# A change to a kernel

A Trainium2 kernel in raw Bass. Each change is traced through the code before it is run; then its result is given, and at the end why.

## The inputs

From the reference program:

~~~python
kernel_name = 'mk_metaformer_d1_conv_nchw768_r4_69ce9d'
~~~

The reference program's inputs, by name, type and shape:

~~~text
x: float32 [8, 192, 16, 16]
L0_conv_Wq: float32 [192, 192]
L0_conv_Wk: float32 [192, 192]
L0_conv_Wv: float32 [192, 192]
L0_conv_Wb: float32 [192, 12]
L0_conv_Wo: float32 [192, 192]
L0_ffn_router_w: float32 [192, 8]
L0_ffn_w_gate: float32 [8, 192, 192]
L0_ffn_w_up: float32 [8, 192, 192]
L0_ffn_w_down: float32 [8, 192, 192]
L0_ffn_ws_gate: float32 [192, 768]
L0_ffn_ws_up: float32 [192, 768]
L0_ffn_ws_down: float32 [768, 192]
L0_ffn_sg_w: float32 [192, 1]
L0_ffn_sg_b: float32 [1]
~~~

## The kernel

This version passes the check below. Parts that the changes do not touch are left out, as marked.

~~~python
import concourse.bass as bass
from concourse import mybir
from contextlib import ExitStack
F32, F32R = mybir.dt.float32, mybir.dt.float32r
ALU = mybir.AluOpType
ACT = mybir.ActivationFunctionType
X = mybir.AxisListType.X
NB, C, L = 8, 192, 256
NH, D = 12, 16
T = 16
NC = L // T
P = 128
C0, C1 = P, C - P
BP, BR, HP, HX = 4, 2, 6, 2
G = HP * D
E, H, HS = 8, 192, 768
UN = E + HS // H
HID = UN * H
KT = HID // P
GRP = [(0, 4), (4, 8), (8, 12), (12, 16), (16, 18)]
NG = len(GRP)
RING = 4
NQK, NVB = 2 * C, C + NH
EARLY = 14
FIRST = 4
LN_EXP = "natural_log_exp_and_others"
def build(nc, x, Wq, Wk, Wv, Wb, Wo, router_w, w_gate, w_up, w_down, ws_gate, ws_up, ws_down, sg_w, sg_b, out):
    ctx = ExitStack()
    with ctx:
        def sb(name, shape, dtype=F32):
            return ctx.enter_context(nc.sbuf_tensor(name, shape, dtype))
        place = {}
        def fixed(name, shape, dtype):
            place[name] = -(-nc.sbuf_base // 32) * 32, shape
            ctx.enter_context(nc.sbuf_tensor(name + "_area", shape, F32))
            return nc.alloc_sbuf_tensor_at(name, shape, dtype, offset=place[name][0])
        def view(name):
            return nc.alloc_sbuf_tensor_at(name + "_unsplit", place[name][1], F32, offset=place[name][0])
        def sem(name):
            return ctx.enter_context(nc.semaphore(name))
        kq_dram = nc.dram_tensor("kq_scratch", [NC, 2, BP, HX, BR, T, G], F32, kind="Internal").ap()
        Whi0 = sb("Whi0", [C0, UN, 2 * H], F32R)
        Wlo0, W1 = fixed("Wlo0", [P, UN, 2 * H], F32R), fixed("W1", [P, UN, 2 * H], F32R)
        raw0, raw1 = view("Wlo0"), view("W1")
        xT0 = sb("xT0", [C0, NB, L])
# ... lines 46 to 60 left out
        rstd_1 = sb("rstd_1", [P, 1])
        h = sb("h", [P, C])
        hT0, hT1 = sb("hT0", [C0, P]), sb("hT1", [C1, P])
        zc = sb("zc", [P, NH])
        qk = sb("qk", [P, 2, HX, HP, D])
        sq = sb("sq", [P, 2, HX, HP, D])
        v = sb("v", [P, HP, HX, D])
        ss, ez, lns, inv = sb("ss", [P, 24]), sb("ez", [P, NH]), sb("lns", [P, 36]), sb("inv", [P, 36])
        ksc = sb("ksc", [P, HX, HP])
        kqn = sb("kqn", [P, 2, HX, G])
        vn = sb("vn", [P, HP, HX, D])
        vT = sb("vT", [P, 2, HP, BR, T])
        KB = sb("KB", [P, BR, T, HP, D])
        QB = sb("QB", [P, BR, T, HP, D])
        Pr = sb("Pr", [P, BR, T, HP, D + 1])
        SH = sb("SH", [P, T, BR, HP, D])
        PQ = sb("PQ", [P, T // 2 * BR * HP, D])
        oT = sb("oT", [P, HP, BR, T])
        otok = sb("otok", [P, C])
        oc0, oc1 = sb("oc0", [C0, P]), sb("oc1", [C1, P])
        st2, mv2 = sb("st2", [P, 6]), sb("mv2", [P, 2])
        ve2, rstd2, nmr2 = sb("ve2", [P, 1]), sb("rstd2", [P, 1]), sb("nmr2", [P, 1])
        h2 = sb("h2", [P, C])
        h2T = sb("h2T", [P, 2 * P])
        hiT, loT = sb("hiT", [P, 2, 2 * P], F32R), sb("loT", [P, 2, 2 * P], F32R)
        negmax, prob = sb("negmax", [P, 1]), sb("prob", [P, E + 1])
        gt, eq, rank = sb("gt", [P, E, E]), sb("eq", [P, E, E]), sb("rank", [P, E])
        sel, den, rden, coef = sb("sel", [P, E]), sb("den", [P, 2]), sb("rden", [P, 2]), sb("coef", [P, 1])
        gate = sb("gate", [P, 2, UN])
        sg, ug = sb("sg", [P, RING, H]), sb("ug", [P, RING, H])
        hid = sb("hid", [P, HID // 2])
        hidT = sb("hidT", [P, 2, 4, P])
        res = sb("res", [P, C])
        bank = [ctx.enter_context(nc.psum_tensor(f"bank{i}", [P, 512], F32)) for i in range(8)]
        bA, bU, bDn = bank[0], bank[2], bank[3]
        bQK = bFa = bank[1]
        TT = bU[:, 0:2 * BR * G].rearrange("p (i b h d) -> p i b h d", i=2, b=BR, h=HP)
        u = bU[:, 2 * BR * G:2 * BR * (G + HP)].rearrange("p (i b h) -> p i b h", i=2, b=BR)
        bUp, bHt = bank[4:6], bank[6:8]
        s_whi, s_wlo0, s_w1, s_clear = (sem(n) for n in (
            "weights_hi_ready", "weights_lo0_ready", "weights_1_ready", "zeros_ready"))
        s_split = sem("tokens_split")
        s_wp, s_wo, s_wr, s_wd = (sem(n) for n in ("wp_in", "wo_in", "wr_in", "wd_in"))
        s_wu = [sem("up_weights0_in"), sem("up_weights1_in")]
        s_x = [sem("x_first_in"), sem("x_rest_in")]
        s_const, s_zero, s_id, s_low = sem("consts_ready"), sem("state_zero"), sem("ident_ready"), sem("lower_ready")
        s_sgb = sem("sgb_ready")
        s_chain = sem("dve_chain")
        s_pool = sem("pool_chain")
        s_act = sem("act_chain")
        s_xs, s_xT, s_st1, s_rs1, s_nm1, s_h, s_xh = (sem(n) for n in (
            "xs_ready", "xT_ready", "stats1_ready", "rstd1_ready", "nmr1_ready", "h_ready", "xh_ready"))
        s_hTp, s_hT, s_qk, s_vb, s_z, s_qks, s_vs, s_sq, s_ss, s_inv = (sem(n) for n in (
            "hT_psum_ready", "hT_ready", "qk_ready", "vb_ready", "z_ready", "qk_silu_ready", "v_silu_ready",
            "squares_ready", "norms_ready", "inv_ready"))
        s_kn, s_qn, s_vn, s_vT, s_place = (sem(n) for n in (
            "k_normed", "q_normed", "v_normed", "vT_ready", "v_placed"))
        s_scr = sem("scratch_written")
        s_KB, s_QB = [sem("KB_half0_in"), sem("KB_half1_in")], [sem("QB_half0_in"), sem("QB_half1_in")]
        s_state, s_pq, s_oT = sem("states_ready"), sem("states_read"), sem("o_summed")
        s_otok, s_ocp, s_oc, s_y, s_st2, s_rs2, s_nm2, s_h2 = (sem(n) for n in (
            "o_by_token", "oc_psum_ready", "oc_ready", "y_ready", "stats2_ready", "rstd2_ready", "nmr2_ready", "h2_ready"))
        s_h2Tp, s_h2T, s_lg, s_nmx, s_pr, s_gate = (sem(n) for n in (
            "h2T_psum_ready", "h2T_ready", "logits_ready", "negmax_ready", "probs_ready", "gates_ready"))
        s_up, s_ug, s_hid = sem("up_ready"), sem("unit_copied"), sem("hidden_ready")
        s_ht, s_htc, s_dg = sem("hidT_psum_ready"), sem("hidT_ready"), sem("down_group_done")
        s_rs_1, s_x1 = sem("one_plus_rstd1_ready"), sem("x1_ready")
        s_res, s_outp, s_outc, s_out = sem("res_ready"), sem("outT_psum_ready"), sem("out_copied"), sem("out_written")
        block = ctx.enter_context(nc.Block())
        def chunks(eng, step):
            def stages(c):
                return dict(X=c + 3, A=c + 2, A2=c + 1, R=c, Fa=c - 1, Fb=c - 2, Fc=c - 3)
            def edge(c):
                step(c, c % 2, {k: n for k, n in stages(c).items() if 0 <= n < NC})
            for c in range(-3, 4):
                edge(c)
            with eng.Fori(0, 4) as k:
                for j in range(2):
                    c = eng.snap(k * 2 + (4 + j))
                    step(c, j, stages(c))
            for c in range(12, NC + 3):
                edge(c)
        def old(w, n):
            return not isinstance(n, int) or n >= 0
        free = [b[:, i * 2 * H:(i + 1) * 2 * H] for b, n in (
            (hid[:, :], 3), (sg[:, :, :].rearrange("p r h -> p (r h)"), 2), (ug[:, :, :].rearrange("p r h -> p (r h)"), 2),
            (hidT[:, :, :, :].rearrange("p a k t -> p (a k t)"), 2)) for i in range(n)]
        def turn_bank(g):
            return g % 2
        @block.sync
        def _(sp):
            def scratch(a):
                sp.wait_ge(s_kn, a + 1)
                sp.wait_ge(s_qn, a + 1)
                for t in range(2):
                    for bp in range(BP):
                        sp.dma_start(kq_dram[bass.ds(a, 1), t, bp].rearrange("z x b i g -> (b i) (z x) g"),
                                     kqn[32 * bp:32 * bp + 32, t]).then_inc(s_scr, 16)
            def spread(a):
                sp.wait_ge(s_scr, (a + 1) * 128)
                for half in range(2):
                    lo, hi = half * (T // 2), (half + 1) * (T // 2)
                    for t, B, arrived, read, n in ((0, KB, s_KB, s_state, 1), (1, QB, s_QB, s_pq, 2)):
                        if old(0, a if not isinstance(a, int) else a - 1):
                            sp.wait_ge(read, a * (2 * n) - n + n * half)
                        for br in range(BR):
                            sp.dma_start(B[:, br, lo:hi].rearrange("p i h d -> p (i h d)"),
                                         kq_dram[bass.ds(a, 1), t, :, :, br, lo:hi].rearrange("z b x i g -> (z b x) (i g)")
                                         .unsqueeze(1).to_broadcast([BP * HX, D, T // 2 * G])).then_inc(arrived[half], 16)
            def load_x(i, lo, hi):
                sp.dma_start(xT0[:, :, lo:hi], x[:, 0:C0, lo:hi].rearrange("b c l -> c b l")).then_inc(s_x[i], 16)
                sp.dma_start(xT1[:, :, lo:hi], x[:, C0:C, lo:hi].rearrange("b c l -> c b l")).then_inc(s_x[i], 16)
            def load_up(i, to, lo, hi):
                for half, we, ws in ((0, w_gate, ws_gate), (H, w_up, ws_up)):
                    sp.dma_start(to[:, 0:E, half:half + H], we[:, lo:hi, :].rearrange("e c h -> c e h")).then_inc(s_wu[i], 16)
                    sp.dma_start(to[:, E:UN, half:half + H], ws[lo:hi, :].rearrange("c (s h) -> c s h", h=H)).then_inc(s_wu[i], 16)
            def store(lo, hi):
                sp.dma_start(out[:, 0:C0, lo:hi].rearrange("b c l -> c b l"), xT0[:, :, lo:hi]).then_inc(s_out, 16)
                sp.dma_start(out[:, C0:C, lo:hi].rearrange("b c l -> c b l"), xT1[:, :, lo:hi]).then_inc(s_out, 16)
            def load():
                load_x(0, 0, FIRST * T)
# ... lines 182 to 194 left out
            def load_later():
                load_x(1, FIRST * T, L)
                load_up(1, raw1[0:C1], C0, C)
                load_up(1, raw1[C1:P], C0, C)
                ke = E * H // P
                sp.dma_start(Wd[:, 0:ke, :], w_down.rearrange("e h c -> (e h) c").rearrange("(k p) c -> p k c", p=P)).then_inc(s_wd, 16)
                sp.dma_start(Wd[:, ke:KT, :], ws_down.rearrange("(k p) c -> p k c", p=P)).then_inc(s_wd, 16)
            def step(c, par, on):
                if "A2" in on:
                    scratch(on["A2"])
                    spread(on["A2"])
                if isinstance(c, int) and c == -1:
                    load_later()
                if isinstance(c, int) and on.get("Fc") == EARLY:
                    sp.wait_ge(s_outc, EARLY)
                    store(0, EARLY * T)
# ... lines 211 to 216 left out
        def _(pe):
            mm, tr = nc.tensor.matmul, nc.tensor.transpose
            def project(dst, a0, a1, w0, w1):
                mm(dst, a0, w0, start=True, stop=False)
                return mm(dst, a1, w1, start=False, stop=True)
            def turn(b, src):
                tr(b[:, 0:P], src[:, 0:C0], ident[:, :])
                return tr(b[0:C1, P:2 * P], src[:, C0:C], ident[:, :])
            def A_x(a):
                pe.wait_ge(s_xs, a + 1)
                if old(0, a if not isinstance(a, int) else a - 1):
                    pe.wait_ge(s_z, a)
                    pe.wait_ge(s_vs, a)
                tr(bA[:, 0:C0], xs0[:, :, :].rearrange("c b t -> c (b t)"), ident[:, :])
                tr(bA[:, C0:C], xs1.rearrange("c b t -> c (b t)"), ident[C1:P, C1:P]).then_inc(s_xT, 1)
            def A_h(a):
                pe.wait_ge(s_xh, a + 1)
                turn(bA, h).then_inc(s_hTp, 1)
            def A_proj(a, first=False):
                if first:
                    pe.wait_ge(s_wp, 8 * 16)
                pe.wait_ge(s_hT, a + 1)
                if old(0, a if not isinstance(a, int) else a - 4):
                    pe.wait_ge(s_nmx, a - 3)
                    pe.wait_ge(s_pr, a - 3)
                project(bQK[:, 0:NQK], hT0[:, :], hT1[:, :], Wp0[:, 0:NQK], Wp1[:, 0:NQK]).then_inc(s_qk, 1)
                project(bA[:, 0:NVB], hT0[:, :], hT1[:, :], Wp0[:, NQK:], Wp1[:, NQK:]).then_inc(s_vb, 1)
            def Fa_o(f):
                pe.wait_ge(s_otok, f + 1)
                pe.wait_ge(s_qks, f + 4 if not isinstance(f, int) else min(f + 4, NC))
                turn(bFa, otok).then_inc(s_ocp, 1)
            def Fa_y(f, first):
                if first:
                    pe.wait_ge(s_wo, 32)
                pe.wait_ge(s_oc, f + 1)
                mm(bFa[:, 0:C], ident[:, :], xh[:, bass.ds(f, 1), :].rearrange("p z c -> p (z c)"), start=True, stop=False)
                mm(bFa[:, 0:C], oc0[:, :], Wo0[:, :], start=False, stop=False)
                mm(bFa[:, 0:C], oc1[:, :], Wo1[:, :], start=False, stop=True).then_inc(s_y, 1)
            def Fa_h(f):
                pe.wait_ge(s_h2, f + 1)
                tr(bFa[:, 0:P], h2[:, 0:C0], ident[:, :])
                tr(bFa[0:C1, P:2 * P], h2[:, C0:C], ident[:, :])
                mm(bFa[C1:P, P:2 * P], h2[:, C0:C], ident[:, :], start=True, stop=True).then_inc(s_h2Tp, 1)
            def Fa_logits(f, first):
                if first:
                    pe.wait_ge(s_wr, 80)
                pe.wait_ge(s_h2T, f + 1)
                project(bFa[:, 0:E + 1], h2T[:, 0:P], h2T[0:C1, P:2 * P], Wr0[:, :], Wr1[:, :]).then_inc(s_lg, 1)
            def Fb_up(f, fp, n, first):
                if first and n == 0:
                    pe.wait_ge(s_wlo0, UN)
                    pe.wait_ge(s_w1, UN)
                if n == 0:
                    pe.wait_ge(s_split, f + 1)
                if n >= 2 or not isinstance(f, int) or f >= 1:
                    pe.wait_ge(s_ug, f * UN + (n - 1))
                to = bUp[n % 2][:, 0:2 * H]
                mm(to, hiT[:, fp, 0:P], Whi0[:, n], start=True, stop=False)
                mm(to, hiT[:, fp, 0:P], Wlo0[:, n], start=False, stop=False)
                mm(to, loT[:, fp, 0:P], Whi0[:, n], start=False, stop=False)
                mm(to, hiT[:, fp, P:2 * P], W1[:, n], start=False, stop=False)
                mm(to, loT[:, fp, P:2 * P], W1[:, n], start=False, stop=True).then_inc(s_up, 1)
            def Fb_turn(f, g):
                lo, hi = GRP[g]
                pe.wait_ge(s_hid, f * UN + -(-hi * P // H))
                if g >= 2:
                    pe.wait_ge(s_htc, f * NG + (g - 1))
                elif g == 0 and (not isinstance(f, int) or f >= 1):
                    pe.wait_ge(s_htc, f * NG)
                for k in range(lo, hi):
                    last = tr(bHt[turn_bank(g)][:, (k - lo) * P:(k - lo + 1) * P], hid[:, k % (KT // 2) * P:(k % (KT // 2) + 1) * P],
                              ident[:, :])
                last.then_inc(s_ht, 1)
            def Fb_down(f, fp, g, first):
                lo, hi = GRP[g]
                if first and g == 0:
                    pe.wait_ge(s_wd, 32)
                pe.wait_ge(s_htc, f * NG + (g + 1))
                if g == 0 and (not isinstance(f, int) or f >= 1):
                    pe.wait_ge(s_outc, f)
                if g == 0:
                    pe.wait_ge(s_x1, f + 1)
                    mm(bDn[:, 0:C], ident[:, :], xh[:, bass.ds(f, 1), :].rearrange("p z c -> p (z c)"), start=True, stop=False)
                for k in range(lo, hi):
                    last = mm(bDn[:, 0:C], hidT[:, turn_bank(g), k - lo, :], Wd[:, k, :], start=False, stop=(k == KT - 1))
                last.then_inc(s_dg, 1)
            def Fc_out(f):
                pe.wait_ge(s_res, f + 1)
                turn(bDn, res).then_inc(s_outp, 1)
            def step(c, par, on):
                X_, A, Fa, Fb, Fc = (on.get(k) for k in ("X", "A", "Fa", "Fb", "Fc"))
                first = isinstance(c, int)
                def do(n, fn, *args):
                    if n is not None:
                        fn(n, *args)
                def up(*ns):
                    for n in ns:
                        do(Fb, Fb_up, par, n, first and Fb == 0)
                def ht(g):
                    do(Fb, Fb_turn, g)
                def dn(g):
                    do(Fb, Fb_down, par, g, first and Fb == 0)
                do(A, A_h)
                do(Fc, Fc_out)
                up(0, 1)
                do(A, A_proj, first and A == 0)
                up(2, 3)
                do(Fa, Fa_o)
                up(4)
                do(Fa, Fa_y, first and Fa == 0)
                ht(0)
                up(5, 6)
                dn(0)
                do(Fa, Fa_h)
                ht(1)
                up(7)
                do(X_, A_x)
                do(Fa, Fa_logits, first and Fa == 0)
                up(8)
                dn(1)
                ht(2)
                up(9, 10, 11)
                ht(3)
                dn(2)
                ht(4)
                dn(3)
                dn(4)
            pe.wait_ge(s_id, 2)
            chunks(pe, step)
        @block.scalar
        def _(act):
            f = nc.scalar.activation
            n = [0]
            def chained(ins):
                n[0] += 1
                ins.then_inc(s_act, 1)
                act.wait_ge(s_act, n[0])
            def A_xs(a):
                if old(0, a if not isinstance(a, int) else a - 1):
                    act.wait_ge(s_xT, a)
                if isinstance(a, int) and a == FIRST:
                    act.wait_ge(s_x[1], 32)
                at = a * T
                f(xs0[:, :, :], xT0[:, :, bass.ds(at, T)], ACT.Copy)
                f(xs1, xT1[:, :, bass.ds(at, T)], ACT.Copy).then_inc(s_xs, 1)
            def A_h(a):
                act.wait_ge(s_nm1, a + 1)
                f(h[:, :], bA[:, 0:C], ACT.Identity, scale=rstd1[:, 0:1], bias=nmr1[:, 0:1]).then_inc(s_h, 1)
                act.wait_ge(s_rs_1, a + 1)
                f(xh[:, bass.ds(a, 1), :].rearrange("p z c -> p (z c)"), bA[:, 0:C], ACT.Identity, scale=rstd_1[:, 0:1],
                  bias=nmr1[:, 0:1]).then_inc(s_xh, 1)
            def A_hT(a):
                act.wait_ge(s_hTp, a + 1)
                f(hT0[:, :], bA[:, 0:P], ACT.Copy)
                f(hT1[:, :], bA[0:C1, P:2 * P], ACT.Copy).then_inc(s_hT, 1)
            def A_silu(a):
                act.wait_ge(s_qk, a + 1)
# ... lines 374 to 377 left out
                f(qk[:, 0], bQK[:, 0:C].rearrange("p (h x d) -> p x h d", h=HP, x=HX), ACT.Silu)
                f(qk[:, 1], bQK[:, C:2 * C].rearrange("p (h x d) -> p x h d", h=HP, x=HX), ACT.Silu).then_inc(s_qks, 1)
                act.wait_ge(s_vb, a + 1)
                act.wait_ge(s_z, a + 1)
                if old(0, a if not isinstance(a, int) else a - 1):
                    act.wait_ge(s_vn, a)
                f(v[:, :, :, :].rearrange("p h x d -> p (h x d)"), bA[:, 0:C], ACT.Silu).then_inc(s_vs, 1)
                act.wait_ge(s_qks, a + 1)
                f(sq[:, :, :, :, :].rearrange("p t x h d -> p (t x h d)"), qk[:, :, :, :, :].rearrange("p t x h d -> p (t x h d)"),
                  ACT.Square).then_inc(s_sq, 1)
            def A_inv(a):
# ... lines 389 to 396 left out
                if old(0, a if not isinstance(a, int) else a - 1):
                    act.wait_ge(s_kn, a)
                    act.wait_ge(s_qn, a)
                    act.wait_ge(s_vn, a)
                f(inv[:, :], lns[:, :], ACT.Exp, scale=-0.5).then_inc(s_inv, 1)
            def place(a, par, half):
                if half == 0:
                    act.wait_ge(s_vT, a + 1)
                if old(0, a if not isinstance(a, int) else a - 1):
                    act.wait_ge(s_state, a * 2 - 1 + half)
                lo = half * (T // 2)
                f(Pr[:, :, lo:lo + T // 2, :, D], vT[:, par, :, :, lo:lo + T // 2].rearrange("p h b i -> p b i h"),
                  ACT.Copy, scale=-1.0).then_inc(s_place, 1)
            def Fa_oc(q):
                act.wait_ge(s_ocp, q + 1)
                f(oc0[:, :], bFa[:, 0:P], ACT.Copy)
                f(oc1[:, :], bFa[0:C1, P:2 * P], ACT.Copy).then_inc(s_oc, 1)
            def Fa_x1(q):
                act.wait_ge(s_st2, q + 1)
                f(xh[:, bass.ds(q, 1), :].rearrange("p z c -> p (z c)"), bFa[:, 0:C], ACT.Copy).then_inc(s_x1, 1)
            def Fa_h(q):
                act.wait_ge(s_nm2, q + 1)
                if old(0, q if not isinstance(q, int) else q - 1):
                    act.wait_ge(s_h2Tp, q)
                f(h2[:, :], bFa[:, 0:C], ACT.Identity, scale=rstd2[:, 0:1],
                  bias=nmr2[:, 0:1]).then_inc(s_h2, 1)
            def Fa_hT(q, fp):
                act.wait_ge(s_h2Tp, q + 1)
                if old(0, q if not isinstance(q, int) else q - 1):
                    act.wait_ge(s_split, q)
                if old(0, q if not isinstance(q, int) else q - 2):
                    act.wait_ge(s_up, q * UN - UN)
                f(h2T[:, :], bFa[:, 0:2 * P], ACT.Copy)
                f(hiT[:, fp], bFa[:, 0:2 * P], ACT.Copy).then_inc(s_h2T, 1)
            def Fa_exp(q):
                act.wait_ge(s_nmx, q + 1)
                if old(0, q if not isinstance(q, int) else q - 1):
                    act.wait_ge(s_gate, q)
                f(prob[:, 0:E], bFa[:, 0:E], ACT.Exp, bias=negmax[:, 0:1])
                f(prob[:, E:E + 1], bFa[:, E:E + 1], ACT.Exp, scale=-1.0, bias=neg_sgb[:, 0:1]).then_inc(s_pr, 1)
            def weights_hi0(m):
                if m == 0:
                    act.wait_ge(s_wu[0], 4 * 16)
                f(Whi0[:, m], raw0[:, m], ACT.Copy).then_inc(s_whi, 1)
            def weights_hi1(m):
                if m == 0:
                    act.wait_ge(s_wu[1], 8 * 16)
                    act.wait_ge(s_clear, len(free))
                if m >= len(free):
                    act.wait_ge(s_w1, m - len(free) + 1)
                f(free[m % len(free)][C1:P].bitcast(F32R), raw1[C1:P, m], ACT.Copy).then_inc(s_whi, 1)
            def unit(q, fp, m):
                act.wait_ge(s_up, q * UN + (m + 1))
                if m >= RING or not isinstance(q, int) or q >= 1:
                    act.wait_ge(s_hid, q * UN + (m + 1 - RING))
                if m == 0:
                    act.wait_ge(s_gate, q + 1)
                f(sg[:, m % RING], bUp[m % 2][:, 0:H], ACT.Silu)
                f(ug[:, m % RING], bUp[m % 2][:, H:2 * H], ACT.Copy, scale=gate[:, fp, m:m + 1]).then_inc(s_ug, 1)
            def hidden(q, g):
                lo, hi = GRP[g]
                act.wait_ge(s_ht, q * NG + (g + 1))
                if g >= 2:
                    act.wait_ge(s_dg, q * NG + (g - 1))
                elif g == 0 and (not isinstance(q, int) or q >= 1):
                    act.wait_ge(s_dg, q * NG)
                w = (hi - lo) * P
                f(hidT[:, turn_bank(g)].rearrange("p k t -> p (k t)")[:, 0:w], bHt[turn_bank(g)][:, 0:w], ACT.Copy).then_inc(s_htc, 1)
            def Fc_res(q):
                act.wait_ge(s_dg, q * NG + NG)
                if old(0, q if not isinstance(q, int) else q - 1):
                    act.wait_ge(s_outp, q)
                f(res[:, :], bDn[:, 0:C], ACT.Copy).then_inc(s_res, 1)
            def Fc_out(q):
                act.wait_ge(s_outp, q + 1)
                at = q * T
                f(xT0[:, :, bass.ds(at, T)], bDn[:, 0:P].rearrange("c (b t) -> c b t", b=NB), ACT.Copy)
                f(xT1[:, :, bass.ds(at, T)], bDn[0:C1, P:2 * P].rearrange("c (b t) -> c b t", b=NB), ACT.Copy).then_inc(s_outc, 1)
            def step(c, par, on):
                X_, A, A2, R, Fa, Fb, Fc = (on.get(k) for k in ("X", "A", "A2", "R", "Fa", "Fb", "Fc"))
                if n[0]:
                    act.sem_clear(s_act)
                    n[0] = 0
                def do(q, fn, *args):
                    if q is not None:
                        fn(q, *args)
                def units(*ms):
                    for m in ms:
                        do(Fb, unit, par, m)
                        if isinstance(c, int) and c == 1:
                            weights_hi1(m)
                def hT(g):
                    do(Fb, hidden, g)
                do(A, A_h)
                do(Fc, Fc_res)
                do(R, place, par, 1)
                units(0)
                do(A, A_hT)
                units(1)
                do(A, A_silu)
                units(2)
                do(X_, A_xs)
                do(Fa, Fa_oc)
                units(3)
                do(Fc, Fc_out)
                units(4)
                hT(0)
                units(5)
                do(Fa, Fa_x1)
                units(6)
                do(Fa, Fa_h)
                do(A2, place, 1 - par, 0)
                do(Fa, Fa_hT, 1 - par)
                hT(1)
                units(7)
                do(A, A_inv)
                if isinstance(c, int) and Fa == 0:
                    act.wait_ge(s_sgb, 1)
                do(Fa, Fa_exp)
                units(8)
                hT(2)
                units(9, 10, 11)
                hT(3)
                hT(4)
                if isinstance(c, int) and c == -1:
                    for m in range(UN):
                        weights_hi0(m)
# ... lines 524 to 528 left out
        def _(pool):
            tt = nc.gpsimd.tensor_tensor
            n = [0]
            def chained(ins):
                n[0] += 1
                ins.then_inc(s_pool, 1)
                pool.wait_ge(s_pool, n[0])
            def rstd(a, ready, mv, ve, out_, eps, done, used):
                pool.wait_ge(ready, a + 1)
                if old(0, a if not isinstance(a, int) else a - 1):
                    pool.wait_ge(used, a)
                chained(tt(ve[:, :], mv[:, 1:2], eps[:, :], ALU.add))
                tt(out_[:, :], ve[:, :], neg_half[:, :], ALU.pow).then_inc(done, 1)
            def A_rstd(a):
                rstd(a, s_st1, mv1, ve1, rstd1, eps6, s_rs1, s_h)
                pool.wait_ge(s_rs1, a + 1)
                if old(0, a if not isinstance(a, int) else a - 1):
                    pool.wait_ge(s_xh, a)
                tt(rstd_1[:, :], rstd1[:, :], one[:, :], ALU.add).then_inc(s_rs_1, 1)
            def A_norm(a):
                pool.wait_ge(s_inv, a + 1)
                if old(0, a if not isinstance(a, int) else a - 1):
                    pool.wait_ge(s_scr, a * 128)
                    pool.wait_ge(s_vT, a)
                tt(kqn[:, 1].rearrange("p x (h d) -> p (x h) d", d=D), qk[:, 0].rearrange("p x h d -> p (x h) d"),
                   inv[:, 0:12].unsqueeze(2).to_broadcast([P, NH, D]), ALU.mult).then_inc(s_qn, 1)
                pool.wait_ge(s_vs, a + 1)
                tt(vn[:, :, :, :].rearrange("p h x d -> p (h x) d"), v[:, :, :, :].rearrange("p h x d -> p (h x) d"),
                   inv[:, 24:36].unsqueeze(2).to_broadcast([P, NH, D]), ALU.mult).then_inc(s_vn, 1)
            def products(c, half, part):
                if part == 0:
# ... lines 560 to 565 left out
                tt(PQ[:, at * BR * HP:(at + n) * BR * HP].rearrange("p (i b h) d -> p i b (h d)", i=n, b=BR),
                   SH[:, lo:lo + n].rearrange("p i b h d -> p i b (h d)"),
                   QB[:, :, lo:lo + n].rearrange("p b i h d -> p i b (h d)"), ALU.mult).then_inc(s_pq, 1)
                if part == 1:
                    pool.wait_ge(s_pq, c * 4 + (2 * half + 2))
            def sums(c, half, w):
                chained(tt(PQ[:, :, 0:w], PQ[:, :, 0:w], PQ[:, :, w:2 * w], ALU.add))
            def rest(c, half):
                lo = half * (T // 2)
                sums(c, half, 4)
                sums(c, half, 2)
                if half == 0 and old(0, c if not isinstance(c, int) else c - 1):
                    pool.wait_ge(s_otok, c)
                s = PQ[:, :, 0:2].rearrange("p (i b h) d -> p i b h d", i=T // 2, b=BR)
                tt(oT[:, :, :, lo:lo + T // 2].rearrange("p h b i -> p i b h"), s[:, :, :, :, 0], s[:, :, :, :, 1],
                   ALU.add).then_inc(s_oT, 1)
            def weights_lo0(m):
                pool.wait_ge(s_whi, m + 1)
                tt(Wlo0[:, m], raw0[:, m], Whi0[:, m].bitcast(F32), ALU.subtract).then_inc(s_wlo0, 1)
            def weights_1(m):
                pool.wait_ge(s_whi, UN + m + 1)
                tt(W1[:, m], raw1[:, m], free[m % len(free)], ALU.subtract).then_inc(s_w1, 1)
            def split(q, fp):
                pool.wait_ge(s_h2T, q + 1)
                tt(loT[:, fp], h2T[:, :], hiT[:, fp].bitcast(F32), ALU.subtract).then_inc(s_split, 1)
            def hidden(q, m):
                pool.wait_ge(s_ug, q * UN + (m + 1))
                if m >= UN // 2 or not isinstance(q, int) or q >= 1:
                    last = ((m - UN // 2) % UN + 1) * H - 1
                    g = [lo * P <= last < hi * P for lo, hi in GRP].index(True)
                    pool.wait_ge(s_ht, q * NG + (g + 1 - (0 if m >= UN // 2 else NG)))
                r = m % (UN // 2)
                tt(hid[:, r * H:(r + 1) * H], sg[:, m % RING], ug[:, m % RING], ALU.mult).then_inc(s_hid, 1)
            def step(c, par, on):
                X_, A2, R, Fa, Fb = (on.get(k) for k in ("X", "A2", "R", "Fa", "Fb"))
                Fo = None if isinstance(c, int) and c == NC else Fa
                if n[0]:
                    pool.sem_clear(s_pool)
                    n[0] = 0
                def do(q, fn, *args):
                    if q is not None:
                        fn(q, *args)
                def units(*ms):
                    for m in ms:
                        do(Fb, hidden, m)
                        if isinstance(c, int) and c == 1:
                            weights_1(m)
                do(A2, A_norm)
                do(Fo, products, 1, 0)
                do(Fo, products, 1, 1)
                do(Fo, sums, 1, 8)
                do(Fo, rest, 1)
                units(0, 1, 2, 3, 4)
                do(Fa, rstd, s_st2, mv2, ve2, rstd2, eps5, s_rs2, s_h2)
                units(5)
                do(R, products, 0, 0)
                do(R, products, 0, 1)
                do(Fa, split, 1 - par)
                units(6, 7)
                do(R, sums, 0, 8)
                do(X_, A_rstd)
                units(8, 9, 10)
                do(R, rest, 0)
                units(11)
                if isinstance(c, int) and c == -1:
                    for m in range(UN):
                        weights_lo0(m)
# ... lines 633 to 648 left out
        def _(dve):
            tt, ts = nc.vector.tensor_tensor, nc.vector.tensor_scalar
            n = [0]
            def count(ins):
                n[0] += 1
                ins.then_inc(s_chain, 1)
                return s_chain, n[0]
            def stats(src, st, mv, done):
                dve.wait_ge(*count(nc.vector.bn_stats(st[:, :], src)))
                nc.vector.bn_aggr(mv[:, :], st[:, :]).then_inc(done, 1)
            def A_stats(a):
                dve.wait_ge(s_xT, a + 1)
                if old(0, a if not isinstance(a, int) else a - 1):
                    dve.wait_ge(s_rs1, a)
                    dve.wait_ge(s_nm1, a)
                stats(bA[:, 0:C], st1, mv1, s_st1)
            def nmr(a, mv, rs, out_, rs_ready, used, done):
                dve.wait_ge(rs_ready, a + 1)
                if old(0, a if not isinstance(a, int) else a - 1):
                    dve.wait_ge(used, a)
                nc.vector.scalar_tensor_tensor(out=out_[:, :], in0=mv[:, 0:1], scalar=-1.0, in1=rs[:, :], op0=ALU.mult,
                                               op1=ALU.mult).then_inc(done, 1)
            def A_z(a):
                dve.wait_ge(s_vb, a + 1)
                if old(0, a if not isinstance(a, int) else a - 1):
                    dve.wait_ge(s_inv, a)
                ts(zc[:, :], bA[:, C:C + NH], -40.0, None, ALU.max).then_inc(s_z, 1)
            def A_ss(a):
                dve.wait_ge(s_sq, a + 1)
                if old(0, a if not isinstance(a, int) else a - 1):
                    dve.wait_ge(s_inv, a)
                nc.vector.tensor_reduce(ss[:, :], sq[:, :, :, :, :].rearrange("p t x h d -> p (t x h) d"), X, ALU.add).then_inc(s_ss, 1)
            def A_kn(a):
                dve.wait_ge(s_inv, a + 1)
                if old(0, a if not isinstance(a, int) else a - 1):
                    dve.wait_ge(s_scr, a * 128)
                w = count(tt(ksc[:, :, :], inv[:, 12:24].rearrange("p (x h) -> p x h", x=HX),
                             inv[:, 24:36].rearrange("p (h x) -> p x h", x=HX), ALU.mult))
                dve.wait_ge(*w)
                tt(kqn[:, 0].rearrange("p x (h d) -> p (x h) d", d=D), qk[:, 1].rearrange("p x h d -> p (x h) d"),
                   ksc[:, :, :].rearrange("p x h -> p (x h)").unsqueeze(2).to_broadcast([P, NH, D]), ALU.mult).then_inc(s_kn, 1)
            def A_vT(a, par):
                dve.wait_ge(s_vn, a + 1)
                if old(0, a if not isinstance(a, int) else a - 2):
                    dve.wait_ge(s_place, a * 2 - 2)
                nc.vector.transpose(vT[:, par].rearrange("p h b i -> p (h b i)"), vn[:, :, :, :].rearrange("p h x d -> p (h x d)")).then_inc(s_vT, 1)
            def Fa_otok(q):
                dve.wait_ge(s_oT, q * 2 + 2)
                if old(0, q if not isinstance(q, int) else q - 1):
                    dve.wait_ge(s_ocp, q)
                nc.vector.transpose(otok[:, :], oT[:, :, :, :].rearrange("p h b i -> p (h b i)")).then_inc(s_otok, 1)
            def last_out():
                dve.wait_ge(s_QB[1], NC * 32)
                dve.wait_ge(s_oT, 2 * NC - 1)
                w = count(tt(PQ[:, :, :].rearrange("p (i b h) d -> p i b (h d)", i=T // 2, b=BR),
                             SH[:, T // 2:T].rearrange("p i b h d -> p i b (h d)"),
                             QB[:, :, T // 2:T].rearrange("p b i h d -> p i b (h d)"), ALU.mult))
                for n in (8, 4, 2):
                    dve.wait_ge(*w)
                    w = count(tt(PQ[:, :, 0:n], PQ[:, :, 0:n], PQ[:, :, n:2 * n], ALU.add))
                dve.wait_ge(*w)
                two = PQ[:, :, 0:2].rearrange("p (i b h) d -> p i b h d", i=T // 2, b=BR)
                tt(oT[:, :, :, T // 2:T].rearrange("p h b i -> p i b h"), two[:, :, :, :, 0], two[:, :, :, :, 1],
                   ALU.add).then_inc(s_oT, 1)
            def Fa_stats(q):
                dve.wait_ge(s_y, q + 1)
                if old(0, q if not isinstance(q, int) else q - 1):
                    dve.wait_ge(s_rs2, q)
                    dve.wait_ge(s_nm2, q)
                stats(bFa[:, 0:C], st2, mv2, s_st2)
            def Fa_max(q):
                dve.wait_ge(s_lg, q + 1)
                nc.vector.tensor_reduce(negmax[:, :], bFa[:, 0:E], X, ALU.max, negate=True).then_inc(s_nmx, 1)
            def Fa_gates(q, fp):
                pe_, po = prob[:, 0:E].unsqueeze(2).to_broadcast([P, E, E]), prob[:, 0:E].unsqueeze(1).to_broadcast([P, E, E])
                w = {}
                def rank1():
                    dve.wait_ge(s_pr, q + 1)
                    if old(0, q if not isinstance(q, int) else q - 2):
                        dve.wait_ge(s_ug, q * UN - UN)
                    w["dif"] = count(tt(gt[:, :, :], po, pe_, ALU.subtract))
                    count(ts(den[:, 1:2], prob[:, E:E + 1], 1.0, None, ALU.add))
                def rank2():
                    dve.wait_ge(*w["dif"])
                    w["eq"] = count(nc.vector.scalar_tensor_tensor(out=eq[:, :, :], in0=gt[:, :, :], scalar=0.0, in1=lower[:, :, :],
                                                                   op0=ALU.is_equal, op1=ALU.mult))
                def rank3():
                    dve.wait_ge(*w["eq"])
                    w["gt"] = count(nc.vector.scalar_tensor_tensor(out=gt[:, :, :], in0=gt[:, :, :], scalar=0.0, in1=eq[:, :, :],
                                                                   op0=ALU.is_gt, op1=ALU.add))
                def rank4():
                    dve.wait_ge(*w["gt"])
                    w["rank"] = count(nc.vector.tensor_reduce(rank[:, :], gt[:, :, :], X, ALU.add))
                def pick():
                    dve.wait_ge(*w["rank"])
                    w["sel"] = count(nc.vector.scalar_tensor_tensor(out=sel[:, :], in0=rank[:, :], scalar=2.0, in1=prob[:, 0:E],
                                                                    op0=ALU.is_lt, op1=ALU.mult))
                def total():
                    dve.wait_ge(*w["sel"])
                    w["den"] = count(nc.vector.tensor_reduce(den[:, 0:1], sel[:, :], X, ALU.add))
                def recip():
                    dve.wait_ge(*w["den"])
                    w["rden"] = count(nc.vector.reciprocal(rden[:, :], den[:, :]))
                def coefs():
                    dve.wait_ge(*w["rden"])
                    w["om"] = count(ts(coef[:, :], rden[:, 1:2], -1.0, 1.0, ALU.mult, ALU.add))
                    count(ts(gate[:, fp, E:UN], one[:, 0:1].to_broadcast([P, UN - E]), rden[:, 1:2], None, ALU.mult))
                def coef2():
                    dve.wait_ge(*w["om"])
                    w["co"] = count(tt(coef[:, :], coef[:, :], rden[:, 0:1], ALU.mult))
                def last():
                    dve.wait_ge(*w["co"])
                    ts(gate[:, fp, 0:E], sel[:, :], coef[:, 0:1], None, ALU.mult).then_inc(s_gate, 1)
                return [rank1, rank2, rank3, rank4, pick, total, recip, coefs, coef2, last]
            def negate_sgb():
                dve.wait_ge(s_wr, 80)
                ts(neg_sgb[:, :], sgb[:, :], -1.0, None, ALU.mult).then_inc(s_sgb, 1)
            def step(c, par, on):
                X_, A, A2, R, Fa, Fb, Fc = (on.get(k) for k in ("X", "A", "A2", "R", "Fa", "Fb", "Fc"))
                gates = Fa_gates(Fa, 1 - par) if Fa is not None else []
                def others(done):
                    def after(n, q, fn, *args):
                        if done == n and q is not None:
                            fn(q, *args)
                    if done == 0 and isinstance(c, int) and c == NC:
                        last_out()
                    after(16, A2, A_kn)
                    after(22, A2, A_vT, 1 - par)
                    after(24, A, A_z)
                    after(26, Fa, Fa_otok)
                    after(34, Fa, Fa_stats)
                    after(39, Fa, nmr, mv2, rstd2, nmr2, s_rs2, s_h2, s_nm2)
                    after(41, A, A_ss)
                    after(48, X_, A_stats)
                    after(50, Fa, Fa_max)
                    if 0 <= done - 54 < len(gates):
                        gates[done - 54]()
                    if done == 63 and isinstance(c, int) and c == 0:
                        negate_sgb()
                    after(64, X_, nmr, mv1, rstd1, nmr1, s_rs1, s_xh, s_nm1)
                if R is None:
                    for k in range(4 * T):
                        others(k)
                if R is not None:
# ... lines 793 to 801 left out
                        def each(fn, waits):
                            got = []
                            for br in range(BR):
                                if waits[br] is not None:
                                    dve.wait_ge(*waits[br])
                                got.append(fn(br))
                            return got
# ... lines 809 to 815 left out
                        def grow(br):
                            ins = tt(SH[:, i, br], prev[:, br], TT[:, i % 2, br], ALU.add)
                            if i % (T // 2) == T // 2 - 1 and br == BR - 1:
                                ins.then_inc(s_state, 1)
                                return s_state, c * 2 + (i // (T // 2) + 1)
                            return count(ins)
# ... lines 822 to 835 left out
_INS = ['x', 'L0_conv_Wq', 'L0_conv_Wk', 'L0_conv_Wv', 'L0_conv_Wb', 'L0_conv_Wo', 'L0_ffn_router_w', 'L0_ffn_w_gate',
        'L0_ffn_w_up', 'L0_ffn_w_down', 'L0_ffn_ws_gate', 'L0_ffn_ws_up', 'L0_ffn_ws_down', 'L0_ffn_sg_w', 'L0_ffn_sg_b']
def kernel(**inputs):
# ... lines 839 to 844 left out
    for name in _INS:
# ... lines 846 to 849 left out
        args.append(nc.dram_tensor(f"in_{name}_dram", a.shape, _mybir.dt.from_np(a.dtype), kind="ExternalInput").ap())
    o = nc.dram_tensor("out_0_dram", (NB, C, L), _mybir.dt.float32, kind="ExternalOutput").ap()
# ... lines 852 to 855 left out
~~~

## The check

Each version is built for the chip and then run in the instruction-level simulator with its race detector on. The run must end, and the outputs must be finite and agree with the reference within bounds. A version can fail by a data race, a semaphore race, a deadlock, NaN or inf, wrong values, a read of memory that it has not written, or a refusal by the build. The simulator fills memory that was never written with NaN and refuses most reads of bytes that still belong to an earlier tile.

## Change 1, to the kernel above

~~~diff
--- before.py
+++ after.py
@@ -23,6 +23,7 @@
 NQK, NVB = 2 * C, C + NH
 EARLY = 14
 FIRST = 4
+HIDDEN_AT = (5, 9, 20, 24, 29, 33, 38, 44, 52, 55, 58, 61)
 LN_EXP = "natural_log_exp_and_others"
 def build(nc, x, Wq, Wk, Wv, Wb, Wo, router_w, w_gate, w_up, w_down, ws_gate, ws_up, ws_down, sg_w, sg_b, out):
     ctx = ExitStack()
@@ -73,6 +74,8 @@
         KB = sb("KB", [P, BR, T, HP, D])
         QB = sb("QB", [P, BR, T, HP, D])
         Pr = sb("Pr", [P, BR, T, HP, D + 1])
+        u = sb("u", [P, 2, BR, HP])
+        TT = sb("TT", [P, 2, BR, HP, D])
         SH = sb("SH", [P, T, BR, HP, D])
         PQ = sb("PQ", [P, T // 2 * BR * HP, D])
         oT = sb("oT", [P, HP, BR, T])
@@ -87,16 +90,14 @@
         gt, eq, rank = sb("gt", [P, E, E]), sb("eq", [P, E, E]), sb("rank", [P, E])
         sel, den, rden, coef = sb("sel", [P, E]), sb("den", [P, 2]), sb("rden", [P, 2]), sb("coef", [P, 1])
         gate = sb("gate", [P, 2, UN])
-        sg, ug = sb("sg", [P, RING, H]), sb("ug", [P, RING, H])
+        sg = sb("sg", [P, RING, H])
         hid = sb("hid", [P, HID // 2])
         hidT = sb("hidT", [P, 2, 4, P])
         res = sb("res", [P, C])
         bank = [ctx.enter_context(nc.psum_tensor(f"bank{i}", [P, 512], F32)) for i in range(8)]
-        bA, bU, bDn = bank[0], bank[2], bank[3]
+        bA, bDn = bank[0], bank[2]
         bQK = bFa = bank[1]
-        TT = bU[:, 0:2 * BR * G].rearrange("p (i b h d) -> p i b h d", i=2, b=BR, h=HP)
-        u = bU[:, 2 * BR * G:2 * BR * (G + HP)].rearrange("p (i b h) -> p i b h", i=2, b=BR)
-        bUp, bHt = bank[4:6], bank[6:8]
+        bUp, bHt = bank[3:6], bank[6:8]
         s_whi, s_wlo0, s_w1, s_clear = (sem(n) for n in (
             "weights_hi_ready", "weights_lo0_ready", "weights_1_ready", "zeros_ready"))
         s_split = sem("tokens_split")
@@ -122,7 +123,7 @@
             "o_by_token", "oc_psum_ready", "oc_ready", "y_ready", "stats2_ready", "rstd2_ready", "nmr2_ready", "h2_ready"))
         s_h2Tp, s_h2T, s_lg, s_nmx, s_pr, s_gate = (sem(n) for n in (
             "h2T_psum_ready", "h2T_ready", "logits_ready", "negmax_ready", "probs_ready", "gates_ready"))
-        s_up, s_ug, s_hid = sem("up_ready"), sem("unit_copied"), sem("hidden_ready")
+        s_up, s_sg, s_hid = sem("up_ready"), sem("unit_silu_ready"), sem("hidden_ready")
         s_ht, s_htc, s_dg = sem("hidT_psum_ready"), sem("hidT_ready"), sem("down_group_done")
         s_rs_1, s_x1 = sem("one_plus_rstd1_ready"), sem("x1_ready")
         s_res, s_outp, s_outc, s_out = sem("res_ready"), sem("outT_psum_ready"), sem("out_copied"), sem("out_written")
@@ -143,7 +144,7 @@
         def old(w, n):
             return not isinstance(n, int) or n >= 0
         free = [b[:, i * 2 * H:(i + 1) * 2 * H] for b, n in (
-            (hid[:, :], 3), (sg[:, :, :].rearrange("p r h -> p (r h)"), 2), (ug[:, :, :].rearrange("p r h -> p (r h)"), 2),
+            (hid[:, :], 3), (sg[:, :, :].rearrange("p r h -> p (r h)"), 2),
             (hidT[:, :, :, :].rearrange("p a k t -> p (a k t)"), 2)) for i in range(n)]
         def turn_bank(g):
             return g % 2
@@ -268,9 +269,9 @@
                     pe.wait_ge(s_w1, UN)
                 if n == 0:
                     pe.wait_ge(s_split, f + 1)
-                if n >= 2 or not isinstance(f, int) or f >= 1:
-                    pe.wait_ge(s_ug, f * UN + (n - 1))
-                to = bUp[n % 2][:, 0:2 * H]
+                if n >= 3 or not isinstance(f, int) or f >= 1:
+                    pe.wait_ge(s_hid, f * UN + (n - 2))
+                to = bUp[n % 3][:, 0:2 * H]
                 mm(to, hiT[:, fp, 0:P], Whi0[:, n], start=True, stop=False)
                 mm(to, hiT[:, fp, 0:P], Wlo0[:, n], start=False, stop=False)
                 mm(to, loT[:, fp, 0:P], Whi0[:, n], start=False, stop=False)
@@ -449,10 +450,7 @@
                 act.wait_ge(s_up, q * UN + (m + 1))
                 if m >= RING or not isinstance(q, int) or q >= 1:
                     act.wait_ge(s_hid, q * UN + (m + 1 - RING))
-                if m == 0:
-                    act.wait_ge(s_gate, q + 1)
-                f(sg[:, m % RING], bUp[m % 2][:, 0:H], ACT.Silu)
-                f(ug[:, m % RING], bUp[m % 2][:, H:2 * H], ACT.Copy, scale=gate[:, fp, m:m + 1]).then_inc(s_ug, 1)
+                f(sg[:, m % RING], bUp[m % 3][:, 0:H], ACT.Silu).then_inc(s_sg, 1)
             def hidden(q, g):
                 lo, hi = GRP[g]
                 act.wait_ge(s_ht, q * NG + (g + 1))
@@ -588,14 +586,6 @@
             def split(q, fp):
                 pool.wait_ge(s_h2T, q + 1)
                 tt(loT[:, fp], h2T[:, :], hiT[:, fp].bitcast(F32), ALU.subtract).then_inc(s_split, 1)
-            def hidden(q, m):
-                pool.wait_ge(s_ug, q * UN + (m + 1))
-                if m >= UN // 2 or not isinstance(q, int) or q >= 1:
-                    last = ((m - UN // 2) % UN + 1) * H - 1
-                    g = [lo * P <= last < hi * P for lo, hi in GRP].index(True)
-                    pool.wait_ge(s_ht, q * NG + (g + 1 - (0 if m >= UN // 2 else NG)))
-                r = m % (UN // 2)
-                tt(hid[:, r * H:(r + 1) * H], sg[:, m % RING], ug[:, m % RING], ALU.mult).then_inc(s_hid, 1)
             def step(c, par, on):
                 X_, A2, R, Fa, Fb = (on.get(k) for k in ("X", "A2", "R", "Fa", "Fb"))
                 Fo = None if isinstance(c, int) and c == NC else Fa
@@ -607,7 +597,6 @@
                         fn(q, *args)
                 def units(*ms):
                     for m in ms:
-                        do(Fb, hidden, m)
                         if isinstance(c, int) and c == 1:
                             weights_1(m)
                 do(A2, A_norm)
@@ -725,7 +714,7 @@
                 def rank1():
                     dve.wait_ge(s_pr, q + 1)
                     if old(0, q if not isinstance(q, int) else q - 2):
-                        dve.wait_ge(s_ug, q * UN - UN)
+                        dve.wait_ge(s_hid, q * UN - UN)
                     w["dif"] = count(tt(gt[:, :, :], po, pe_, ALU.subtract))
                     count(ts(den[:, 1:2], prob[:, E:E + 1], 1.0, None, ALU.add))
                 def rank2():
@@ -760,6 +749,17 @@
                     dve.wait_ge(*w["co"])
                     ts(gate[:, fp, 0:E], sel[:, :], coef[:, 0:1], None, ALU.mult).then_inc(s_gate, 1)
                 return [rank1, rank2, rank3, rank4, pick, total, recip, coefs, coef2, last]
+            def hidden(q, fp, m):
+                if m == 0:
+                    dve.wait_ge(s_gate, q + 1)
+                dve.wait_ge(s_sg, q * UN + (m + 1))
+                if m >= UN // 2 or not isinstance(q, int) or q >= 1:
+                    last = ((m - UN // 2) % UN + 1) * H - 1
+                    g = [lo * P <= last < hi * P for lo, hi in GRP].index(True)
+                    dve.wait_ge(s_ht, q * NG + (g + 1 - (0 if m >= UN // 2 else NG)))
+                r = m % (UN // 2)
+                nc.vector.scalar_tensor_tensor(out=hid[:, r * H:(r + 1) * H], in0=bUp[m % 3][:, H:2 * H], scalar=gate[:, fp, m:m + 1],
+                                               in1=sg[:, m % RING], op0=ALU.mult, op1=ALU.mult).then_inc(s_hid, 1)
             def negate_sgb():
                 dve.wait_ge(s_wr, 80)
                 ts(neg_sgb[:, :], sgb[:, :], -1.0, None, ALU.mult).then_inc(s_sgb, 1)
@@ -772,9 +772,11 @@
                             fn(q, *args)
                     if done == 0 and isinstance(c, int) and c == NC:
                         last_out()
+                    if done in HIDDEN_AT:
+                        after(done, Fb, hidden, par, HIDDEN_AT.index(done))
                     after(16, A2, A_kn)
                     after(22, A2, A_vT, 1 - par)
-                    after(24, A, A_z)
+                    after(14, A, A_z)
                     after(26, Fa, Fa_otok)
                     after(34, Fa, Fa_stats)
                     after(39, Fa, nmr, mv2, rstd2, nmr2, s_rs2, s_h2, s_nm2)
~~~

### Trace

1. Hunks in order.
- `HIDDEN_AT = (5, 9, 20, 24, 29, 33, 38, 44, 52, 55, 58, 61)` is new: twelve slots for units 0 to 11.
- `u` and `TT` become SBUF tensors instead of views of `bU` in PSUM.
- `ug` is removed; `free` drops its two areas, from nine to seven.
- `bDn` moves to bank 2; `bUp` becomes banks 3 to 5; `bHt` stays 6 and 7.
- `s_ug` becomes `s_sg`.
- `Fb_up` waits on `s_hid` and indexes `n % 3`.
- ScalarE `unit` drops the gate wait and the `ug` copy, and increments `s_sg`.
- GpSimd `hidden` is removed; a VectorE `hidden` replaces it, reading `bUp`, `gate` and `sg`.
- `rank1` waits on `s_hid` instead of `s_ug`.
- `others` calls `hidden` at the listed slots, and `A_z` moves from 24 to 14.

2. Space. `u` adds 2·2·6·4 = 96 B and `TT` adds 2·2·6·16·4 = 1536 B per partition; `ug` gave back 4·192·4 = 3072 B. Net use shrinks by 1440 B; the total cannot be formed because lines 46 to 60 are left out. Eight banks are still allocated, each with one role: 0, 1, 2, 3 to 5, 6 to 7. `TT` and `u` keep their shapes; the lines that write them are partly left out.

3. Does the smaller `free` list break the weight split? ScalarE `weights_hi1` for m ≥ 7 waits `s_w1` ≥ m − 6, so m = 11 needs 5. GpSimd at c == 1 issues `units(0, 1, 2, 3, 4)` before its `rstd` wait on `s_st2`, and those five need only `s_whi` ≥ 13 to 17, which ScalarE supplies at m = 0 to 4 with no `s_w1` wait. The area sizes fit: `hid` has 1152 = 3·384 elements, `sg` 768 = 2·384, `hidT` 1024 ≥ 768. The lines that increment `s_clear` are left out.

4. Could VectorE write `hid` at c = 2 while GpSimd still reads it as a `free` area? The first `hidden(0, ·, 0)` waits `s_sg` ≥ 1; that needs `unit` 0, which needs `s_up` ≥ 1; and PE issued that only after `pe.wait_ge(s_w1, UN)`. All twelve reads are finished by then.

5. Bank reuse in `bUp`. Unit n reuses the bank of unit n − 3. For n = 3, f = 0 the wait is `s_hid` ≥ 1, so unit 0 is consumed. For f = 1, n = 0 it is ≥ 10, so unit 9 of chunk 0 is consumed, and 9 % 3 = 0 matches. For n = 11 it is f·12 + 9, unit 8. VectorE and ScalarE both read one bank, at different columns; the Trainium skill's PSUM page says two engines on the same bank and quadrant collide even for two reads. Here `dve.wait_ge(s_sg, q * UN + (m + 1))` puts VectorE after ScalarE's read, and the `s_hid` wait puts the next PE write after VectorE.

6. Legality of the new instruction: `scalar_tensor_tensor` takes `in0` from PSUM, `in1` from SBUF and a [P, 1] pointer scalar. That is one PSUM tensor input, within the PSUM page's limit, and every operand starts at partition 0.

7. Gate reuse. Chunk q writes `gate[:, q % 2]`. `rank1` waits `s_hid` ≥ (q − 1)·12, which covers chunk q − 2. Those instructions sit in an earlier step of VectorE's own queue, so the wait can be met. The shared-expert part written in `coefs` is counted on `s_chain` before `w["co"]`, which is awaited before `last` raises `s_gate`.

8. Does placing `hidden` on VectorE's in-order stream create a cycle? Each slot must come after everything that ScalarE's matching `unit` needs from VectorE in the same step. Take c = 2: X = 5, A = 4, A2 = 3, R = 2, Fa = 1, Fb = 0.
- Unit 0 (slot 5): ScalarE passes `A_h`, which uses `s_nm1` from the previous step. PE's `up(0)` follows `A_h`; Fc is absent. Met.
- Unit 1 (slot 9): behind `A_hT`, which needs `s_hTp` from PE `A_h`. Met.
- Unit 2 (slot 20): behind `A_silu`, which waits `act.wait_ge(s_z, a + 1)`. `A_z` is now at slot 14, ahead of 20. Its `s_vn` wait is for A2, supplied by GpSimd's first call. Lines 374 to 377 are left out. No cycle in the printed lines.

9. Unit 3 (slot 24). ScalarE's order is `units(2)`, `do(X_, A_xs)`, `do(Fa, Fa_oc)`, `units(3)`. So `unit` 3 is behind `Fa_oc(1)`, whose first line is `act.wait_ge(s_ocp, q + 1)`, that is `s_ocp` ≥ 2. PE raises `s_ocp` once per `Fa_o`, and `Fa_o(1)` opens with `pe.wait_ge(s_otok, f + 1)`, that is `s_otok` ≥ 2. Who makes `s_otok` 2? Only `Fa_otok(1)` on VectorE, called by `after(26, Fa, Fa_otok)`.

10. VectorE reaches slot 24 before slot 26. There `HIDDEN_AT.index(24)` is 3, so `hidden(0, 0, 3)` waits `s_sg` ≥ 4. `s_sg` stands at 3 after units 0 to 2; the fourth increment is `unit` 3's. The loop is: VectorE slot 24 waits for ScalarE `unit` 3; ScalarE waits in `Fa_oc(1)` for PE `Fa_o(1)`; PE waits for VectorE slot 26.

11. Can an earlier increment open the loop? `s_otok` is 1 after c = 1 (Fa = 0), and `s_ocp` is 1. No other printed line raises either. Could PE or ScalarE run past its wait? ScalarE and VectorE are strict FIFO by the Trainium skill's TensorE page; PE only pulls weight loads ahead, and a transpose behind the `s_otok` wait cannot start.

12. Could the left-out calls of `others` take 26 before 24? At c = 2, R = 2 and the calling lines are partly left out, though the gate chain at 54 to 63 wants `done` rising. At c = 16, R is None, Fa = 15 and Fb = 14, and the printed `for k in range(4 * T): others(k)` visits 24 before 26. There the loop is the same: `s_sg` ≥ 172, `s_ocp` ≥ 16, `s_otok` ≥ 16. So the printed lines alone contain the cycle.

13. Remaining slots, briefly.
- Unit 4 (29) is behind `Fc_out`, fed by PE early in the step.
- Unit 5 (33) is behind `hT(0)`, needing units 0 to 2.
- Unit 6 (38) is behind `Fa_x1`, fed by `Fa_stats` at 34.
- Unit 7 (44) is behind `Fa_h`, fed by `nmr` at 39, and `hT(1)`, needing units up to 5.
- Unit 8 (52) is behind `Fa_exp`, fed by `Fa_max` at 50.
- Units 9 to 11 need `hT(2)`, which needs unit 7.

Each of these slots follows its VectorE producer; only unit 3 precedes one.

14. Weighing: memory ordering, bank reuse and operand rules hold in the printed lines. The unit 3 slot closes a three-engine wait cycle that no schedule avoids, first at c = 2, the first step with both Fa and Fb. The expected outcome is a hang.

Verdict before the run: it deadlocks (chance of passing: 3 in 100).

### Result

The version deadlocked.

~~~text
DeadlockException: Deadlock detected!
simulate(): machine quiescent with 13 timeline(s) still parked — deadlock:
  Core 0: DVE waits for ACT, ACT waits for PE, PE waits for DVE.
  The program has branches, so an instruction said to be still to come may never run.
  Core 0: DVE is stuck at I-4924 (TensorScalarPtr, kernel.py:761): unit_silu_ready (Sem166) is 3 and must be >= 4. ACT I-2409 (Activation, kernel.py:453) would add 1, but comes 2 instructions after I-2406, where ACT is stuck; 116 more instructions would add to it.
  Core 0: ACT is stuck at I-2406 (Activation, kernel.py:413): oc_psum_ready (Sem152) is 1 and must be >= 2. PE I-582 (Matmult, kernel.py:225) would add 1, but comes 2 instru
~~~

## Trying a fix

Steps 9 to 11 found this fault: I-4924 is unit 3's `hidden` (s_sg 3, needs 4), and I-2406 is `Fa_oc` (s_ocp 1, needs 2); the cut message blames PE. Unit 3's slot must follow `Fa_otok` at 26; 27 suffices, leaving `Fa_otok` in place.

~~~diff
--- before.py
+++ after.py
@@ -24,5 +24,5 @@
 EARLY = 14
 FIRST = 4
-HIDDEN_AT = (5, 9, 20, 24, 29, 33, 38, 44, 52, 55, 58, 61)
+HIDDEN_AT = (5, 9, 20, 27, 29, 33, 38, 44, 52, 55, 58, 61)
 LN_EXP = "natural_log_exp_and_others"
 def build(nc, x, Wq, Wk, Wv, Wb, Wo, router_w, w_gate, w_up, w_down, ws_gate, ws_up, ws_down, sg_w, sg_b, out):
~~~

With slot 27, VectorE issues `Fa_otok` first, so PE can raise `s_ocp`, ScalarE can pass `Fa_oc`, and unit 3 can raise `s_sg`. The tuple stays ascending with twelve distinct slots, and unit 4 at 29 still follows. No count or space changes. The other printed slots follow their producers. The remaining risk is a later fault hidden by this one, likely in left-out state or A_silu lines; a pass is expected. Chance of passing: 86 in 100.

The patched version passed the check.

The run confirms that 27 breaks the cycle in the simulator; the patched version was not run on a chip. The patch cures the fault by changing one slot, adds no wait and keeps the whole change. It gives up issuing unit 3's multiply ahead of `Fa_otok`. Moving `after(26, Fa, Fa_otok)` ahead of slot 24 is another place to mend, untested. The forecast's mention of left-out state and `A_silu` lines was a guess. The message does not blame PE, as the forecast says: it reports the cycle `DVE waits for ACT, ACT waits for PE, PE waits for DVE`, and it is cut before it names the instruction where PE is stuck, so that place, `Fa_o`, is read from the code.

## Why change 1 failed

An in-order stream must issue an instruction on which an awaited increment depends before it issues the wait, whichever engines lie between. The rule comes from the code's semaphore order, with the skill page's strict FIFO for ScalarE and VectorE.

Before the change GpSimd did this multiply, so VectorE reached `Fa_otok` without waiting for unit 3.

A chip would hang as well (not run): no increment can arrive from elsewhere.

The trace in hindsight. The forecast was right, by the right cause; steps 9 to 11 decided it. The 172 and 16 of step 12 for c = 16 also match a recount from the code. One detail of step 2 is false: the banks do not each have one role, since `bQK = bFa = bank[1]` gives bank 1 two; nothing in the outcome rests on it. Step 12 left the c = 2 slot order to partly omitted lines; the stall has exactly the c = 2 values, which settles it. Step 8 rested partly on left-out `A_silu` lines. The patched version keeps slots 5, 9 and 20 and passes, which settles that doubt in the simulator, and settles the space total that step 2 could not form for the build.

To carry over. When work moves onto another engine's in-order stream at fixed slots, check for each slot that every instruction of that stream on which the awaited producer depends, through any engine, is issued before the slot.
